# A change to a kernel

A Trainium2 kernel in raw Bass. Each change is traced through the code before it is run; then its result is given, and at the end why.

## The inputs

From the reference program:

~~~python
kernel_name = 'mk_adj_preln_d4_adj_r2_d3ea9e'
~~~

The reference program's inputs, by name, type and shape:

~~~text
x: float32 [8, 1024, 256]
adj: float32 [8, 1024, 1024]
L0_gnn_Wq_w: float32 [256, 256]
L0_gnn_Wq_b: float32 [256]
L0_gnn_Wk_w: float32 [256, 256]
L0_gnn_Wk_b: float32 [256]
L0_gnn_Wv_w: float32 [256, 256]
L0_gnn_Wv_b: float32 [256]
L1_gnn_w: float32 [256, 256]
L2_gnn_W: float32 [256, 512]
L3_gnn_Wv: float32 [256, 256]
L3_gnn_bv: float32 [256]
L3_gnn_aw: float32 [512, 1]
L3_gnn_ab: float32 [1]
L3_gnn_Wk: float32 [3, 256, 256]
L3_gnn_bk: float32 [3, 256]
~~~

## The kernel

This version passes the check below. Parts that the changes do not touch are left out, as marked.

~~~python
from contextlib import ExitStack
import concourse.bass as bass
from concourse import mybir
F32 = mybir.dt.float32
F32R = mybir.dt.float32r
ALU = mybir.AluOpType
ACT = mybir.ActivationFunctionType
P = 128
B, N, D = 8, 1024, 256
NB = N // P
FB = D // P
CH = 512
BPC = CH // P
NT = NB * (N // CH)
NV = NT // 2
RW = D + 2
ACCS = 4
S_BANK = 4
HRING = 3
RING = 3
LN_EPS, DEG_EPS, SUM_EPS = 1e-5, 1e-6, 1e-12
LNS = 4 * NB
RES = 5 * NB
L0, L1, L2, L3A, L3B = (NB * k for k in range(5))
BLOCKS_PE = "O4 T0 O5 J0 T1 T2 J1 O6 T3 J2 T4 J3 O7 T5 J4 T6 J5"
BLOCKS_ACT = "N0 H0 N1 N2 R0 H1 N3 H2 R1 N4 H3 R2 N5 H4 R3 N6 H5 R4 H6 R5 N7 H7 R6 R7"
BLOCKS_DVE = ("X0 S0 X1 S1 X2 S2 H0 X3 S3 R0 H1 X4 S4 H2 R1 X5 S5 H3 X6 S6 R2 H4 R3 X7 S7 H5 R4 H6 R5 "
              "H7 R6 R7")
WEIGHTS_PE = ("O4 T0 O5 J0 T1 T2 J1 O6 T3 J2 T4 J3 I0 O7 T5 J4 T6 J5 G0 T7 J6 G1 J7 I1 G2 G3 V0 G4 V1 "
              "V2 G5 V3 G6 G7 V4 V5 V6 V7")
WEIGHTS_ACT = ("N0 H0 N1 N2 R0 H1 N3 H2 R1 N4 H3 R2 N5 H4 R3 N6 I0 H5 R4 H6 R5 E0 N7 H7 G0 R6 R7 E1 W0 "
               "I1 G1 E2 W1 G2 E3 W2 G3 E4 W3 G4 E5 G5 W4 E6 G6 W5 G7 E7 W6 K0 K1 K2 K3 W7 "
               "K4 K5 K6 K7")
WEIGHTS_DVE = ("X0 S0 X1 S1 X2 S2 H0 X3 S3 R0 H1 X4 S4 H2 R1 X5 S5 H3 X6 S6 R2 H4 R3 X7 S7 L0 H5 R4 H6 R5 L1 "
               "P0 H7 R6 L2 P1 R7 O0 L3 P2 O1 L4 P3 O2 O3 L5 P4 O4 L6 P5 O5 L7 P6 O6 P7 O7 Y0 Y1 Y2 Y3 "
               "Y4 Y5 Y6 Y7")
TAIL_PE = "E0 E1 T4 E2 T5 E3 J4 T6 J5 T7 F4 J6 F5 J7 F6 F7"
TAIL_ACT = "N4 N5 H4 N6 H5 R4 H6 N7 R5 H7 R6 R7"
TAIL_DVE = "X4 S4 X5 S5 X6 S6 X7 S7 H4 H5 R4 H6 R5 H7 R6 R7"
START = "t0 R0 t1 R1 R2 t2 R3 R4 t3 R5 R6 R7"
LAST_PE = "E0 E1 T0 E2 T1 E3 T2 F4 T3 F5 T4 F6 T5 F7 T6 O4 T7 O5 O6 O7"
LAST_DVE = "S0 S1 S2 H0 S3 H1 S4 H2 S5 H3 S6 H4 S7 H5 X0 X1 X2 X3 H6 H7 X4 X5 X6 X7"
def gnn_program(nc, x_d, adjT_d, Wq_d, Wk_d, bq_d, bk_d, WvT_d, bv_d, w1_d, w2_d,
                wv3T_d, bv3_d, aw_d, ab_d, wk2_d, wk10_d, bk3_d, out_d):
    ctx = ExitStack()
    with ctx:
        def sb(name, shape, dt=F32):
            return ctx.enter_context(nc.sbuf_tensor(name, shape, dt))
        def sem(name):
            return ctx.enter_context(nc.semaphore(name))
        KB = 1024
        base = -(-nc.sbuf_base // 32) * 32
        sb("slab", [P, 108 * KB // 4])
        def at(name, shape, dt, off):
            return nc.alloc_sbuf_tensor_at(name, shape, dt, offset=base + off)
        a_hi = at("a_hi", [P, NB, N], F32R, 0)
        a_lo = at("a_lo", [P, NB, N], F32R, 32 * KB)
        a_work = at("a_work", [P, NB, N], F32, 32 * KB)
        t_hi = at("t_hi", [P, FB, N], F32R, 64 * KB)
        t_lo = at("t_lo", [P, FB, N], F32R, 72 * KB)
        g1 = at("g1", [P, NB, D], F32, 64 * KB)
        si = at("si", [P, N], F32, 72 * KB)
        si2 = at("si2", [P, N], F32, 76 * KB)
        p_hi = at("p_hi", [P, RING, CH], F32R, 80 * KB)
        p_lo = at("p_lo", [P, RING, CH], F32R, 86 * KB)
        p_work = at("p_work", [P, RING, CH], F32, 86 * KB)
        own = at("own", [P, NB, D], F32, 80 * KB)
        ht_hi = at("ht_hi", [P, FB, N], F32R, 92 * KB)
        ht_lo = at("ht_lo", [P, FB, N], F32R, 100 * KB)
        wq_raw = at("wq_raw", [P, FB, D], F32, 0)
        wk_raw = at("wk_raw", [P, FB, D], F32, 2 * KB)
        wv_raw = at("wv_raw", [P, FB, D], F32, 4 * KB)
        w1_raw = at("w1_raw", [P, FB, D], F32, 6 * KB)
        wv3_raw = at("wv3_raw", [P, FB, D], F32, 8 * KB)
# ... lines 75 to 90 left out
        x = sb("x", [P, NB, D])
        r_hi = [sb(f"r{k}_hi", [P, NB, RW], F32R) for k in range(2)]
        r_lo = [sb(f"r{k}_lo", [P, NB, RW], F32R) for k in range(2)]
        adj_in = sb("adj_in", [P, 2, 2, CH])
        wm = [sb(f"wm_{s}", [P, FB, D], F32R) for s in ("hi", "lo")]
# ... lines 96 to 102 left out
        bk_row = sb("bk_row", [P, D])
# ... lines 104 to 118 left out
        den = sb("den", [P, NB])
        rden = sb("rden", [P, NB])
        ps = ctx.enter_context(nc.psum_tensor("ps", [P, 8, CH], F32))
# ... lines 122 to 136 left out
        res_done, res_read = sem("res_done"), sem("res_read")
        den_done, rden_done, x2_done, out_done = sem("den_done"), sem("rden_done"), sem("x2_done"), sem("out_done")
# ... lines 139 to 141 left out
        gh_done, g1_done, own_done = sem("gh_done"), sem("g1_done"), sem("own_done")
        ghi_done, glo_done = sem("ghi_done"), sem("glo_done")
        SETUP_BB = 2 + 2 + 1 + 2 * 5 + 5 + 2
        SETUP_V = SETUP_BB + FB * (2 * 3 + 3 + 2) + 4
        R_OF = {L0: 0, L1: 1, L2: 0, L3A: 1, L3B: 0}
        N_W = 15
        def tr_bank(l, j):
            return 7 if j % 2 == 0 or (l == 1 and j < BPC) else 5
        def pj_bank(l, j):
            return 6 if j % 2 == 0 or (l == 1 and j < BPC) else 4
        def last_use(bank, l, j):
            q = l * NB + j
            return next((p + 1 for p in range(q - 1, -1, -1) if bank(*divmod(p, NB)) == bank(l, j)), 0)
        T_BANKS = (7, 5, 7, 5)
        SI_BANKS = (0, 1)
        GH_BANKS = (2, 3) + (6, 4) * 3
        NEXT = 4
        def blk(j):
            return slice(j * P, (j + 1) * P)
        def pair(v):
            c, m = v // (NB // 2), v % (NB // 2) * 2
            return slice(m, m + 2), chunk(c)
        def chunk(c):
            return slice(c * CH, (c + 1) * CH)
        block = ctx.enter_context(nc.Block())
        @block.sync
        def _(sp):
            def halves(w):
                return w.rearrange("(a p) n -> p a n", p=P)
            for dst, src in (
                (wq_raw[:], halves(Wq_d)), (wk_raw[:], halves(Wk_d)), (wv_raw[:], halves(WvT_d)),
                (w1_raw[:], halves(w1_d)), (wv3_raw[:], halves(wv3T_d)), (wk2_raw[:], halves(wk2_d)),
                (w2_raw[:], halves(w2_d)), (wk10_raw[:], halves(wk10_d)),
                (bk3_raw[:], bk3_d.partition_broadcast(P)), (bv_row[:], bv_d.partition_broadcast(P)),
                (bq_raw[:], bq_d), (bk_raw[:], bk_d), (bv3_raw[:], bv3_d), (aw_raw[:], aw_d),
                (ab_raw[:], ab_d.partition_broadcast(P)),
            ):
                sp.dma_start(dst, src).then_inc(w_loaded, 16)
            def load_x(i):
                sp.dma_start(x_in[:], x_d[bass.ds(i, 1)].rearrange("b (j p) d -> p (b j) d", p=P)
                             if not isinstance(i, int) else
                             x_d[i].rearrange("(j p) d -> p j d", p=P)).then_inc(x_loaded, 16)
            def load_adj(i, s):
                c, pair_of = s % 8 // 4, s % 4
                src = adjT_d[i] if isinstance(i, int) else adjT_d[bass.ds(i, 1)]
                if isinstance(i, int):
                    src = src.rearrange("(a m p) n -> a p m n", m=2, p=P)[pair_of][:, :, chunk(c)]
                else:
                    src = src.rearrange("b (a m p) n -> a p (b m) n", m=2, p=P)[pair_of][:, :, chunk(c)]
                sp.dma_start(adj_in[:, s % 2], src).then_inc(adj_loaded[s % 2], 16)
            def freed(i, s):
                if s <= 9:
                    sp.wait_ge(mul_done, i * NT + 2 * (s - 1))
                    sp.sem_inc(passed_sp, 1)
                    sp.wait_ge(alo_done, i * NV + s - 1)
                else:
                    sp.wait_ge(mul3_done, i * NV + s - 9)
                sp.sem_inc(passed_sp, 1)
            def graph(i, more):
                for s in range(2, 8):
                    freed(i, s)
                    load_adj(i, s)
                sp.wait_ge(res_read, i * RES + L1)
                sp.sem_inc(passed_sp, 1)
                load_x(i + 1 if more else i)
                for s in range(8, 16):
                    freed(i, s)
                    load_adj(i, s)
                if more:
                    for s in range(16, 18):
                        freed(i, s)
                        load_adj(i + 1, s - 16)
            load_x(0)
            for s in range(2):
                load_adj(0, s)
            with sp.Fori(0, B - 1) as i:
                graph(i, True)
            graph(B - 1, False)
        @block.gpsimd
        def _(pool):
            gp = nc.gpsimd
            gp.memset(ident[:], 0.0).then_inc(setup_p, 1)
            gp.memset(minus_half[:], -0.5).then_inc(setup_p, 1)
            pool.wait_ge(setup_p, 2)
            gp.affine_select(out=ident[:], in_=ident[:], compare_op=ALU.not_equal, fill=1.0, base=0,
                             pattern=[[-1, P]], channel_multiplier=1).then_inc(setup_p, 1)
            pool.wait_ge(w_loaded, 16 * N_W)
            def rstds(i, l, j):
                q = l * NB + j + 1
                pool.wait_ge(mv_done, i * LNS + q)
                pool.sem_inc(passed_p, 1)
                gp.tensor_scalar(ve[:, j:j + 1], mv[:, j, 1:2], LN_EPS, 1.0, ALU.add, ALU.mult).then_inc(ve_done, 1)
                pool.wait_ge(ve_done, i * LNS + q)
                gp.tensor_tensor(rstd[:, j:j + 1], ve[:, j:j + 1], minus_half[:], ALU.pow).then_inc(rstd_done, 1)
                pool.wait_ge(rstd_done, i * LNS + q)
                pool.sem_inc(passed_p, 1)
                gp.tensor_scalar(nmr[:, j:j + 1], mv[:, j, 0:1], rstd[:, j:j + 1], -1.0,
                                 ALU.mult, ALU.mult).then_inc(nmr_done, 1)
            def split_adj(i, v):
                mb, n = pair(v)
                pool.wait_ge(ahi_done, i * NV + v + 1)
                gp.tensor_tensor(a_lo[:, mb, n], adj_in[:, v % 2], a_hi[:, mb, n].bitcast(F32),
                                 ALU.subtract).then_inc(alo_done, 1)
            def w_split(i, v):
                mb, n = pair(v)
                pool.wait_ge(whi_done, i * NV + v + 1)
                gp.tensor_tensor(a_lo[:, mb, n], a_work[:, mb, n], a_hi[:, mb, n].bitcast(F32),
                                 ALU.subtract).then_inc(wlo_done, 1)
            def split_g(i, j):
                pool.wait_ge(ghi_done, i * NB + j + 1)
                gp.tensor_tensor(r_lo[0][:, j, 0:D], g1[:, j], r_hi[0][:, j, 0:D].bitcast(F32),
                                 ALU.subtract).then_inc(glo_done, 1)
            for j in range(NB):
                rstds(0, 0, j)
            with pool.Fori(0, B) as i:
                for j in range(NB):
                    pool.wait_ge(h_done, i * LNS + j + 1)
                    gp.tensor_tensor(x_in[:, j], x_in[:, j], bv_row[:], ALU.add).then_inc(xb_done, 1)
                for v in range(NV):
                    split_adj(i, v)
                    if v >= NV // 2 and v < NV // 2 + 2:
                        rstds(i, 1, 2 * v - NB)
                        rstds(i, 1, 2 * v - NB + 1)
                for j in range(BPC, NB):
                    rstds(i, 1, j)
                for j in range(NB):
                    rstds(i, 2, j)
                for j in range(NB):
                    rstds(i, 3, j)
                for v in range(NV):
                    w_split(i, v)
                    if v == NV - 2:
                        for j in range(BPC):
                            split_g(i, j)
                for j in range(BPC, NB):
                    split_g(i, j)
                for j in range(NB):
                    rstds(i, NEXT, j)
        @block.scalar
        def _(act):
            sc = nc.scalar
            def norm(i, l, j):
                q = l * NB + j + 1
                act.wait_ge(nmr_done, i * LNS + q)
                if q > HRING:
                    act.wait_ge(tr_done, i * LNS + q - HRING)
                src = x_in if l in (0, NEXT) else x
                sc.activation(h[:, (q - 1) % HRING], src[:, j], ACT.Relu, bias=nmr[:, j:j + 1],
                              scale=rstd[:, j:j + 1]).then_inc(h_done, 1)
            def ht(i, l, j):
                act.wait_ge(tr_done, i * LNS + l * NB + j + 1)
                sc.copy(ht_hi[:, :, blk(j)],
                        ps[:, tr_bank(l, j), 0:D].rearrange("p (a n) -> p a n", a=FB)).then_inc(hthi_done, 1)
            def right(i, l, j):
                k = l % 2
                act.wait_ge(pj_done, i * LNS + l * NB + j + 1)
                if l == 2:
                    sc.copy(own[:, j], ps[:, pj_bank(l, j), D:2 * D])
                sc.copy(r_hi[k][:, j, 0:D], ps[:, pj_bank(l, j), 0:D]).then_inc(rhi_done, 1)
            def t_split(i, v):
                db, c = v // 2, v % 2
                act.wait_ge(tp_done, i * 4 + v + 1)
                sc.activation(t_hi[:, db, chunk(c)], ps[:, T_BANKS[v]], ACT.Identity,
                              bias=tc[:, db:db + 1]).then_inc(thi_done, 1)
            def weighed(i, t):
                c, m = divmod(t, NB)
                if m == NB - 1:
                    act.wait_ge(res_done, i * RES + (c + 1) * BPC)
                else:
                    act.wait_ge(pv_done, i * (NT - 2) + t - c + 1)
            def expo(i, t):
                m = t % NB
                act.wait_ge(s_done, i * NT + t + 1)
                if t >= RING:
                    weighed(i, t - RING)
                sc.activation(p_work[:, t % RING], ps[:, S_BANK + t % 2], ACT.Exp,
                              bias=g[:, m:m + 1]).then_inc(exp_done, 1)
            def p_split(i, t):
                act.wait_ge(mul_done, i * NT + t + 1)
                sc.copy(p_hi[:, t % RING], p_work[:, t % RING]).then_inc(phi_done, 1)
            def si_copy(i, c):
                act.wait_ge(si_done, i * 2 + c + 1)
                sc.copy(si[:, chunk(c)], ps[:, SI_BANKS[c]]).then_inc(si_read, 1)
                sc.mul(si2[:, chunk(c)], ps[:, SI_BANKS[c]], 0.2).then_inc(si_read, 1)
            def exp3(i, v):
                mb, n = pair(v)
                for m in range(mb.start, mb.stop):
                    act.wait_ge(leaky_done, i * NT + 2 * v + m - mb.start + 1)
                    sc.activation(a_work[:, m, n], a_work[:, m, n], ACT.Exp,
                                  bias=sj2[:, m:m + 1]).then_inc(e3_done, 1)
            def w_split(i, v):
                mb, n = pair(v)
                act.wait_ge(mul3_done, i * NV + v + 1)
                sc.copy(a_hi[:, mb, n], a_work[:, mb, n]).then_inc(whi_done, 1)
            def g1_copy(i, k):
                act.wait_ge(gh_done, i * NB + k + 1)
                sc.copy(g1[:, k], ps[:, GH_BANKS[k], 0:D]).then_inc(g1_done, 1)
            def g_split(i, j):
                act.wait_ge(res_read, i * RES + L3A + j + 1)
                sc.copy(r_hi[0][:, j, 0:D], g1[:, j]).then_inc(ghi_done, 1)
            act.wait_ge(setup_v, SETUP_V)
            AFTER = {8: [(norm, 0), (norm, 1)], 9: [(ht, 0)], 10: [(norm, 2), (ht, 1)],
                     11: [(norm, 3), (right, 0)], 12: [(ht, 2), (right, 1)],
                     13: [(ht, 3), (right, 2)], 14: [(right, 3)]}
            steps = {"N": norm, "H": ht, "R": right, "I": lambda i, l, c: si_copy(i, c),
                     "E": lambda i, l, v: exp3(i, v),
                     "W": lambda i, l, v: w_split(i, v), "G": lambda i, l, k: g1_copy(i, k),
                     "K": lambda i, l, j: g_split(i, j)}
            for j in range(NB):
                norm(0, 0, j)
                ht(0, 0, j)
            with act.Fori(0, B) as i:
                for what, j in START.split():
                    (t_split(i, int(j)) if what == "t" else right(i, 0, int(j)))
                expo(i, 0)
                for t in range(NT):
                    if t + 1 < NT:
                        expo(i, t + 1)
                    p_split(i, t)
                    for what, j in AFTER.get(t, ()):
                        what(i, 1, j)
                for l, order in ((1, TAIL_ACT), (2, BLOCKS_ACT), (3, WEIGHTS_ACT)):
                    for what, j in order.split():
                        steps[what](i, l, int(j))
                for j in range(NB):
                    norm(i, NEXT, j)
                    ht(i, NEXT, j)
                for c in range(2):
                    act.wait_ge(out_done, i * NB + (c + 1) * BPC)
                    act.dma_start(out_d[bass.ds(i, 1)].rearrange("b (c j p) d -> c p (b j) d", c=2, p=P)[c],
                                  x[:, c * BPC:(c + 1) * BPC]).then_inc(stored, 16)
            act.wait_ge(stored, 16 + 32 * B)
        @block.vector
        def _(dve):
            ve_ = nc.vector
            steps = [0]
            def link(ins):
                steps[0] += 1
                ins.then_inc(setup_v, 1)
                dve.wait_ge(setup_v, steps[0])
            def split(w, dst, src):
                link(ve_.tensor_copy(dst(w[0]), src))
                link(ve_.tensor_tensor(dst(w[1]), src, dst(w[0]).bitcast(F32), ALU.subtract))
            for k in range(2):
                ve_.memset(r_hi[k][:, :, D:D + 1].bitcast(F32), 1.0)
                ve_.memset(r_hi[k][:, :, D + 1:RW].bitcast(F32), 0.0)
                link(ve_.memset(r_lo[k][:, :, D:RW].bitcast(F32), 0.0))
            for w in wv + wk2:
                link(ve_.memset(w[:, :, D:RW].bitcast(F32), 0.0))
            link(ve_.memset(ui_full[:], 1.0))
            dve.wait_ge(w_loaded, 16 * N_W)
            for weights, raw in ((wv, wv_raw), (w1, w1_raw), (wk2, wk2_raw)):
                split(weights, lambda w: w[:, :, 0:D], raw[:])
            for weights, raw in ((w2, w2_raw), (wk10, wk10_raw)):
                split(weights, lambda w: w[:], raw[:])
            link(ve_.tensor_tensor(bk_two[:], bk3_raw[:, 0], bk3_raw[:, 1], ALU.add))
            link(ve_.tensor_tensor(bk_row[:], bk_two[:], bk3_raw[:, 2], ALU.add))
            link(ve_.tensor_tensor(bb[:, 0], bq_raw[:], bk_raw[:], ALU.mult))
            link(ve_.tensor_tensor(aws[:], aw_raw[:, 0], aw_raw[:, 1], ALU.add))
            link(ve_.tensor_tensor(bb[:, 1], bv3_raw[:], aws[:], ALU.mult))
            assert steps[0] == SETUP_BB
            dve.wait_ge(setup_pe, 1)
# ... lines 404 to 415 left out
            ve_.memset(u[:, 0, 0:1], 0.0).then_inc(stored, 16)
            assert steps[0] == SETUP_V, steps[0]
            def stats(i, l, j):
                q = l * NB + j + 1
                if l in (0, NEXT):
                    if j == 0:
                        dve.wait_ge(x_loaded, i * 16 + (16 if l == 0 else 32))
                elif l == 3:
                    dve.wait_ge(x2_done, i * NB + j + 1)
                else:
                    dve.wait_ge(res_read, i * RES + (l - 1) * NB + j + 1)
                src = x_in if l in (0, NEXT) else x
                ve_.bn_stats(bn[:, j], src[:, j]).then_inc(bn_done, 1)
                dve.wait_ge(bn_done, i * LNS + q)
                dve.sem_inc(passed_v, 1)
                ve_.bn_aggr(mv[:, j], bn[:, j]).then_inc(mv_done, 1)
            def ht(i, l, j):
                dve.wait_ge(hthi_done, i * LNS + l * NB + j + 1)
                ve_.tensor_tensor(ht_lo[:, :, blk(j)], ps[:, tr_bank(l, j), 0:D].rearrange("p (a n) -> p a n", a=FB),
                                  ht_hi[:, :, blk(j)].bitcast(F32), ALU.subtract).then_inc(htlo_done, 1)
            def right(i, l, j):
                k = l % 2
                dve.wait_ge(rhi_done, i * LNS + l * NB + j + 1)
                last = ps[:, pj_bank(l, j), D:D + 1]
                if l == 0:
                    ve_.tensor_scalar(g[:, j:j + 1], last, g0[:], None, ALU.add)
                if l == 3:
                    ve_.tensor_scalar(sj8[:, j:j + 1], last, s0[:], 0.8, ALU.add, ALU.mult)
                    ve_.tensor_scalar(sj2[:, j:j + 1], last, s0[:], 0.2, ALU.add, ALU.mult)
                ve_.tensor_tensor(r_lo[k][:, j, 0:D], ps[:, pj_bank(l, j), 0:D],
                                  r_hi[k][:, j, 0:D].bitcast(F32), ALU.subtract).then_inc(rlo_done, 1)
            def res0(i, j):
                dve.wait_ge(res_done, i * RES + L0 + j + 1)
                ve_.reciprocal(rden[:, j:j + 1], ps[:, j % ACCS, D:D + 1]).then_inc(rden_done, 1)
                if j == 0:
                    dve.wait_ge(stored, i * 32 + 16)
                dve.wait_ge(xb_done, i * NB + j + 1)
                dve.wait_ge(rden_done, i * 3 * NB + j + 1)
                ve_.scalar_tensor_tensor(out=x[:, j], in0=ps[:, j % ACCS, 0:D], scalar=rden[:, j:j + 1],
                                         in1=x_in[:, j], op0=ALU.mult, op1=ALU.add).then_inc(res_read, 1)
            def res1(i, j):
                dve.wait_ge(res_done, i * RES + L1 + j + 1)
                ve_.tensor_tensor(x[:, j], ps[:, j % ACCS, 0:D], x[:, j], ALU.add).then_inc(res_read, 1)
            def divide(i, a, j, op, eps, k):
                dve.wait_ge(res_done, i * RES + a + j + 1)
                ve_.tensor_scalar(den[:, j:j + 1], ps[:, j % ACCS, D:D + 1], eps, None, op).then_inc(den_done, 1)
                dve.wait_ge(den_done, i * 2 * NB + (k - 1) * NB + j + 1)
                ve_.reciprocal(rden[:, j:j + 1], den[:, j:j + 1]).then_inc(rden_done, 1)
                dve.wait_ge(rden_done, i * 3 * NB + k * NB + j + 1)
            def res2(i, j):
                divide(i, L2, j, ALU.max, DEG_EPS, 1)
                ve_.scalar_tensor_tensor(out=u[:, j % 2], in0=ps[:, j % ACCS, 0:D], scalar=rden[:, j:j + 1],
                                         in1=own[:, j], op0=ALU.mult, op1=ALU.add).then_inc(res_read, 1)
                dve.wait_ge(res_read, i * RES + L2 + j + 1)
                ve_.scalar_tensor_tensor(out=x[:, j], in0=u[:, j % 2], scalar=0.0, in1=x[:, j],
                                         op0=ALU.max, op1=ALU.add).then_inc(x2_done, 1)
            def res3a(i, j):
                divide(i, L3A, j, ALU.add, SUM_EPS, 2)
                ve_.scalar_tensor_tensor(out=g1[:, j], in0=ps[:, j % ACCS, 0:D], scalar=rden[:, j:j + 1],
                                         in1=g1[:, j], op0=ALU.mult, op1=ALU.add).then_inc(res_read, 1)
            def res3b(i, j):
                dve.wait_ge(res_done, i * RES + L3B + j + 1)
                ve_.scalar_tensor_tensor(out=u[:, j % 2], in0=ps[:, j % ACCS, 0:D], scalar=rden[:, j:j + 1],
                                         in1=own[:, j], op0=ALU.mult, op1=ALU.add).then_inc(res_read, 1)
                dve.wait_ge(res_read, i * RES + L3B + j + 1)
                ve_.scalar_tensor_tensor(out=x[:, j], in0=u[:, j % 2], scalar=0.0, in1=x[:, j],
                                         op0=ALU.max, op1=ALU.add).then_inc(out_done, 1)
            def adj_loads(i, s):
                dve.wait_ge(adj_loaded[s % 2], i * 128 + 16 * (s // 2 + 1))
            def product(i, t):
                c, m = divmod(t, NB)
                adj = adj_in[:, t // 2 % 2, t % 2]
                if t % 2 == 0:
                    mb, n = pair(t // 2)
                    adj_loads(i, t // 2)
                    ve_.tensor_copy(a_hi[:, mb, n], adj_in[:, t // 2 % 2]).then_inc(ahi_done, 1)
                dve.wait_ge(exp_done, i * NT + t + 1)
                ve_.tensor_tensor(p_work[:, t % RING], p_work[:, t % RING], adj, ALU.mult).then_inc(mul_done, 1)
            def p_split(i, t):
                dve.wait_ge(phi_done, i * NT + t + 1)
                ve_.tensor_tensor(p_lo[:, t % RING], p_work[:, t % RING],
                                  p_hi[:, t % RING].bitcast(F32), ALU.subtract).then_inc(plo_done, 1)
            def product3(i, v):
                mb, n = pair(v)
                adj_loads(i, NV + v)
                dve.wait_ge(e3_done, i * NT + 2 * v + 2)
                ve_.tensor_tensor(a_work[:, mb, n], a_work[:, mb, n], adj_in[:, v % 2],
                                  ALU.mult).then_inc(mul3_done, 1)
            def leaky(i, v):
                mb, n = pair(v)
                dve.wait_ge(rlo_done, i * LNS + 3 * NB + mb.stop)
                dve.wait_ge(si_read, i * 4 + (2 if v < NV // 2 else 4))
                for m in range(mb.start, mb.stop):
                    ve_.scalar_tensor_tensor(out=a_work[:, m, n], in0=si[:, n], scalar=sj8[:, m:m + 1],
                                             in1=si2[:, n], op0=ALU.add, op1=ALU.max).then_inc(leaky_done, 1)
            def own3(i, k):
                dve.wait_ge(g1_done, i * NB + k + 1)
                ve_.tensor_tensor(own[:, k], ps[:, GH_BANKS[k], D:2 * D], bk_row[:], ALU.add).then_inc(own_done, 1)
            AFTER = {8: [(stats, 0), (stats, 1)], 9: [(stats, 2), (ht, 0)], 10: [(stats, 3), (ht, 1)],
                     11: [(right, 0)], 12: [(ht, 2), (right, 1)], 13: [(ht, 3), (right, 2)],
                     14: [(right, 3)]}
            for j in range(NB):
                stats(0, 0, j)
                if j >= 2:
                    ht(0, 0, j - 2)
            ht(0, 0, NB - 2)
            ht(0, 0, NB - 1)
            def t_split(i, v):
                db, c = v // 2, v % 2
                dve.wait_ge(thi_done, i * 4 + v + 1)
                ve_.scalar_tensor_tensor(out=t_lo[:, db, chunk(c)], in0=ps[:, T_BANKS[v]],
                                         scalar=tc[:, db:db + 1], in1=t_hi[:, db, chunk(c)].bitcast(F32),
                                         op0=ALU.add, op1=ALU.subtract).then_inc(tlo_done, 1)
            with dve.Fori(0, B) as i:
                for what, j in START.split():
                    (t_split(i, int(j)) if what == "t" else right(i, 0, int(j)))
                product(i, 0)
                for t in range(NT):
# ... lines 534 to 536 left out
                    if t == NB:
                        for j in range(BPC):
                            res0(i, j)
                    for what, j in AFTER.get(t, ()):
                        what(i, 1, j)
                for l, res, order in ((1, res0, TAIL_DVE), (2, res1, BLOCKS_DVE), (3, res2, WEIGHTS_DVE)):
                    steps = {"X": res, "S": lambda i, j: stats(i, l, j), "H": lambda i, j: ht(i, l, j),
                             "R": lambda i, j: right(i, l, j), "L": leaky, "P": product3, "O": own3,
                             "Y": res3a}
                    for what, j in order.split():
                        steps[what](i, int(j))
                for what, j in LAST_DVE.split():
                    {"X": res3b, "S": lambda i, j: stats(i, NEXT, j),
                     "H": lambda i, j: ht(i, NEXT, j)}[what](i, int(j))
        @block.tensor
        def _(pe):
            mm = nc.tensor.matmul
            pe.wait_ge(w_loaded, 16 * N_W)
            pe.wait_ge(setup_v, SETUP_BB)
# ... lines 556 to 568 left out
            def three(out, a_hi_, a_lo_, b_hi, b_lo, first, last):
                mm(out, a_hi_, b_hi, start=first, stop=False)
                mm(out, a_hi_, b_lo, start=False, stop=False)
                return mm(out, a_lo_, b_hi, start=False, stop=last)
            def tr(i, l, j):
                q = l * NB + j
                pe.wait_ge(h_done, i * LNS + q + 1)
                if last_use(tr_bank, l, j):
                    pe.wait_ge(htlo_done, i * LNS + last_use(tr_bank, l, j))
                for fb in range(FB):
                    last = nc.tensor.transpose(ps[:, tr_bank(l, j), blk(fb)], h[:, q % HRING, blk(fb)], ident[:])
                last.then_inc(tr_done, 1)
            def pj(i, l, j):
                q = l * NB + j
                w = (wv, w1, w2, wk2)[l]
                width = w[0].shape[2]
                pe.wait_ge(htlo_done, i * LNS + q + 1)
                if last_use(pj_bank, l, j):
                    pe.wait_ge(rlo_done, i * LNS + last_use(pj_bank, l, j))
                for fb in range(FB):
                    last = three(ps[:, pj_bank(l, j), 0:width], ht_hi[:, fb, blk(j)], ht_lo[:, fb, blk(j)],
                                 w[0][:, fb], w[1][:, fb], fb == 0, fb == FB - 1)
                last.then_inc(pj_done, 1)
            def agg(i, a, m, j, wait=None):
                k = R_OF[a]
                n = a + j
                if m == 0 and n >= ACCS and n - L3A not in range(ACCS):
                    pe.wait_ge(res_read, i * RES + n - ACCS + 1)
                last = three(ps[:, j % ACCS, 0:RW], a_hi[:, m, blk(j)], a_lo[:, m, blk(j)],
                             r_hi[k][:, m], r_lo[k][:, m], m == 0, m == NB - 1)
                if m == NB - 1:
                    last.then_inc(res_done, 1)
            def group(i, a, m):
                if a == L3B:
                    pe.wait_ge(glo_done, i * NB + m + 1)
                else:
                    pe.wait_ge(rlo_done, i * LNS + a + m + 1)
                for j in range(BPC):
                    agg(i, a, m, j)
            def single(i, a, j):
                for m in range(NB):
                    agg(i, a, m, j)
            def score(i, t):
                c, m = divmod(t, NB)
                if t == 0:
                    pe.wait_ge(tlo_done, i * 4 + 4)
                    pe.wait_ge(rlo_done, i * LNS + NB)
                if t >= 2:
                    pe.wait_ge(exp_done, i * NT + t - 1)
                for db in range(FB):
                    last = three(ps[:, S_BANK + t % 2], t_hi[:, db, blk(m)], t_lo[:, db, blk(m)],
                                 ht_hi[:, db, chunk(c)], ht_lo[:, db, chunk(c)], db == 0, db == FB - 1)
                last.then_inc(s_done, 1)
            def weigh(i, t):
                c, m = divmod(t, NB)
                pe.wait_ge(plo_done, i * NT + t + 1)
                for j in range(BPC):
                    n = c * BPC + j
                    if m == 0 and n >= ACCS:
                        pe.wait_ge(res_read, i * RES + n - ACCS + 1)
                    last = three(ps[:, j, 0:RW], p_hi[:, t % RING, blk(j)], p_lo[:, t % RING, blk(j)],
                                 r_hi[0][:, m], r_lo[0][:, m], m == 0, m == NB - 1)
                    if m == NB - 1:
                        last.then_inc(res_done, 1)
                    elif j == BPC - 1:
                        last.then_inc(pv_done, 1)
            def run(i, l, a, order):
                f = {L0: L1, L1: L2, L3B: L3B}.get(a)
                for what, j in order.split():
                    j = int(j)
                    if what == "T":
                        tr(i, l, j)
                    elif what == "J":
                        pj(i, l, j)
                    elif what == "O":
                        single(i, a, j)
                    elif what == "F":
                        group(i, f, j)
                    elif what == "I":
                        si_product(i, j)
                    elif what == "G":
                        gh(i, j)
                    elif what == "V":
                        weighed(i, j)
                    else:
                        early(i, f, j)
            def early(i, a, j):
                if j == 0:
                    if a == L3B:
                        pe.wait_ge(glo_done, i * NB + BPC)
                    else:
                        pe.wait_ge(rlo_done, i * LNS + a + BPC)
                        pe.wait_ge(alo_done, i * NV + NV)
                for m in range(BPC):
                    agg(i, a, m, j)
            def t_product(i, v):
                db, c = v // 2, v % 2
                pe.wait_ge(htlo_done, i * LNS + NB)
                if v >= 2:
                    pe.wait_ge(tlo_done, i * 4 + v - 1)
                for fb in range(FB):
                    last = three(ps[:, T_BANKS[v]], wm[0][:, fb, blk(db)], wm[1][:, fb, blk(db)],
                                 ht_hi[:, fb, chunk(c)], ht_lo[:, fb, chunk(c)], fb == 0, fb == FB - 1)
                last.then_inc(tp_done, 1)
            def si_product(i, c):
                pe.wait_ge(htlo_done, i * LNS + 3 * NB + (c + 1) * BPC)
                pe.wait_ge(res_read, i * RES + L2 + BPC + SI_BANKS[c] + 1)
                for fb in range(FB):
                    last = three(ps[:, SI_BANKS[c]], wui[0][:, fb], wui[1][:, fb], ht_hi[:, fb, chunk(c)],
                                 ht_lo[:, fb, chunk(c)], fb == 0, fb == FB - 1)
                last.then_inc(si_done, 1)
            def gh(i, k):
                if k < 2:
                    pe.wait_ge(res_read, i * RES + L2 + BPC + GH_BANKS[k] + 1)
                elif k < 4:
                    pe.wait_ge(rlo_done, i * LNS + LNS + k - 3)
                else:
                    pe.wait_ge(own_done, i * NB + k - 1)
                for fb in range(FB):
                    last = three(ps[:, GH_BANKS[k]], ht_hi[:, fb, blk(k)], ht_lo[:, fb, blk(k)],
                                 wk10[0][:, fb], wk10[1][:, fb], fb == 0, fb == FB - 1)
                last.then_inc(gh_done, 1)
            def weighed(i, v):
                c = v // (NB // 2)
                if v == 0:
                    pe.wait_ge(own_done, i * NB + 2)
                    pe.wait_ge(si_read, i * 4 + 4)
                pe.wait_ge(wlo_done, i * NV + v + 1)
                for m in range(2 * v % NB, 2 * v % NB + 2):
                    for j in range(c * BPC, (c + 1) * BPC):
                        agg(i, L3A, m, j)
            AFTER = {8: [(tr, 0)], 9: [(tr, 1)], 10: [(pj, 0)], 11: [(tr, 2), (pj, 1)],
                     12: [(tr, 3), (pj, 2)], 13: [(pj, 3)]}
            for j in range(NB):
                tr(0, 0, j)
            with pe.Fori(0, B) as i:
                for what, j in START.split():
                    (t_product(i, int(j)) if what == "t" else pj(i, 0, int(j)))
                score(i, 0)
                score(i, 1)
                pe.wait_ge(rlo_done, i * LNS + NB)
                for t in range(NT):
                    if t + 2 < NT:
                        score(i, t + 2)
                    weigh(i, t)
                    for what, j in AFTER.get(t, ()):
                        what(i, 1, j)
                run(i, 1, L0, TAIL_PE)
                run(i, 2, L1, BLOCKS_PE + " F0 T7 J6 F1 F2 J7 F3 F4 F5 F6 F7")
                run(i, 3, L2, WEIGHTS_PE)
                pe.wait_ge(own_done, i * NB + NB)
                pe.wait_ge(si_read, i * 4 + 4)
                run(i, NEXT, L3B, LAST_PE)
def kernel(x, adj, L0_gnn_Wq_w, L0_gnn_Wq_b, L0_gnn_Wk_w, L0_gnn_Wk_b, L0_gnn_Wv_w, L0_gnn_Wv_b,
           L1_gnn_w, L2_gnn_W, L3_gnn_Wv, L3_gnn_bv, L3_gnn_aw, L3_gnn_ab, L3_gnn_Wk, L3_gnn_bk):
    import numpy as np
    import concourse.bacc as bacc
    from concourse.bass_utils import run_bass_kernel_spmd
    def col(v):
        return np.asarray(v).reshape(-1, P).T
    def row(v):
        return np.asarray(v).reshape(1, -1)
    Wk, W2 = np.asarray(L3_gnn_Wk), np.asarray(L2_gnn_W)
    arrays = {
        "x": x,
        "adjT": np.asarray(adj).transpose(0, 2, 1),
        "wq": L0_gnn_Wq_w, "wk": L0_gnn_Wk_w,
        "bq": col(L0_gnn_Wq_b), "bk": col(L0_gnn_Wk_b),
        "wvT": np.asarray(L0_gnn_Wv_w).T, "bv": row(L0_gnn_Wv_b),
        "w1": L1_gnn_w,
        "w2": np.concatenate([W2[:, D:].T, W2[:, :D].T], axis=1),
        "wv3T": np.asarray(L3_gnn_Wv).T, "bv3": col(L3_gnn_bv),
        "aw": np.asarray(L3_gnn_aw).reshape(2, FB, P).transpose(2, 0, 1), "ab": row(L3_gnn_ab),
        "wk2": Wk[2], "wk10": np.concatenate([Wk[1], Wk[0]], axis=1),
        "bk3": L3_gnn_bk,
    }
    nc = bacc.Bacc("TRN2", target_bir_lowering=False, num_devices=1)
    arrays = {f"{n}_dram": np.ascontiguousarray(a) for n, a in arrays.items()}
    args = [nc.dram_tensor(n, a.shape, mybir.dt.from_np(a.dtype), kind="ExternalInput").ap()
            for n, a in arrays.items()]
    out = nc.dram_tensor("out_dram", (B, N, D), F32, kind="ExternalOutput").ap()
    gnn_program(nc, *args, out)
    r = run_bass_kernel_spmd(nc, [arrays], core_ids=[0])
    return r.results[0]["out_dram"]
~~~

## The check

Each version is built for the chip and then run in the instruction-level simulator with its race detector on. The run must end, and the outputs must be finite and agree with the reference within bounds. A version can fail by a data race, a semaphore race, a deadlock, NaN or inf, wrong values, a read of memory that it has not written, or a refusal by the build. The simulator fills memory that was never written with NaN and refuses most reads of bytes that still belong to an earlier tile. The race detector takes semaphore waits and drains, with what follows from them, as order. Queue order serves between TensorE's matmuls and transposes, except in the row-tile case below; on another engine it does not order a compute instruction's write after an earlier compute instruction's read, whatever the distance. It also counts as data races, when nothing orders them, two engines on one PSUM bank and 32-partition quadrant, reads included; two matmuls from different row tiles of one tiling mode into one bank and quadrant; and two Pool instructions in which different Q7 cores both read or both write the same 16 partitions, the cores being counted from each operand's start partition. A wait on an engine's compute instruction covers its earlier compute instructions. Most reads of SBUF or PSUM bytes last written under another tensor's name are refused, padding included.

## Change 1, to the kernel above

~~~diff
--- before.py
+++ after.py
@@ -21,25 +21,27 @@
 LN_EPS, DEG_EPS, SUM_EPS = 1e-5, 1e-6, 1e-12
 LNS = 4 * NB
 RES = 5 * NB
+DEN = NB + 2
+RDEN = DEN + 2
 L0, L1, L2, L3A, L3B = (NB * k for k in range(5))
 BLOCKS_PE = "O4 T0 O5 J0 T1 T2 J1 O6 T3 J2 T4 J3 O7 T5 J4 T6 J5"
 BLOCKS_ACT = "N0 H0 N1 N2 R0 H1 N3 H2 R1 N4 H3 R2 N5 H4 R3 N6 H5 R4 H6 R5 N7 H7 R6 R7"
 BLOCKS_DVE = ("X0 S0 X1 S1 X2 S2 H0 X3 S3 R0 H1 X4 S4 H2 R1 X5 S5 H3 X6 S6 R2 H4 R3 X7 S7 H5 R4 H6 R5 "
               "H7 R6 R7")
-WEIGHTS_PE = ("O4 T0 O5 J0 T1 T2 J1 O6 T3 J2 T4 J3 I0 O7 T5 J4 T6 J5 G0 T7 J6 G1 J7 I1 G2 G3 V0 G4 V1 "
-              "V2 G5 V3 G6 G7 V4 V5 V6 V7")
+WEIGHTS_PE = ("O4 T0 O5 J0 T1 T2 J1 O6 T3 J2 T4 J3 I0 O7 T5 J4 T6 J5 G0 T7 J6 G1 J7 I1 G2 G3 G4 V0 G5 V1 "
+              "G6 V2 G7 V3 V4 V5 V6 V7")
 WEIGHTS_ACT = ("N0 H0 N1 N2 R0 H1 N3 H2 R1 N4 H3 R2 N5 H4 R3 N6 I0 H5 R4 H6 R5 E0 N7 H7 G0 R6 R7 E1 W0 "
-               "I1 G1 E2 W1 G2 E3 W2 G3 E4 W3 G4 E5 G5 W4 E6 G6 W5 G7 E7 W6 K0 K1 K2 K3 W7 "
-               "K4 K5 K6 K7")
+               "I1 G1 E2 W1 G2 E3 W2 G3 G4 E4 W3 E5 G5 W4 E6 G6 W5 E7 W6 G7 K0 K1 K2 K3 W7")
 WEIGHTS_DVE = ("X0 S0 X1 S1 X2 S2 H0 X3 S3 R0 H1 X4 S4 H2 R1 X5 S5 H3 X6 S6 R2 H4 R3 X7 S7 L0 H5 R4 H6 R5 L1 "
-               "P0 H7 R6 L2 P1 R7 O0 L3 P2 O1 L4 P3 O2 O3 L5 P4 O4 L6 P5 O5 L7 P6 O6 P7 O7 Y0 Y1 Y2 Y3 "
-               "Y4 Y5 Y6 Y7")
+               "P0 H7 R6 L2 P1 R7 L3 P2 L4 P3 L5 P4 L6 P5 L7 P6 P7 D0 Y0 Y1 Y2 Y3")
+WEIGHTS_POOL = "W0 W1 W2 W3 W4 W5 W6 K0 K1 K2 K3 W7 S0 S1 S2 B0 B1 K4 K5 K6 K7 S3 S4 S5 S6 S7"
 TAIL_PE = "E0 E1 T4 E2 T5 E3 J4 T6 J5 T7 F4 J6 F5 J7 F6 F7"
 TAIL_ACT = "N4 N5 H4 N6 H5 R4 H6 N7 R5 H7 R6 R7"
 TAIL_DVE = "X4 S4 X5 S5 X6 S6 X7 S7 H4 H5 R4 H6 R5 H7 R6 R7"
 START = "t0 R0 t1 R1 R2 t2 R3 R4 t3 R5 R6 R7"
-LAST_PE = "E0 E1 T0 E2 T1 E3 T2 F4 T3 F5 T4 F6 T5 F7 T6 O4 T7 O5 O6 O7"
-LAST_DVE = "S0 S1 S2 H0 S3 H1 S4 H2 S5 H3 S6 H4 S7 H5 X0 X1 X2 X3 H6 H7 X4 X5 X6 X7"
+LAST_PE = "T0 E0 T1 E1 T2 E2 T3 E3 F4 F5 T4 F6 T5 F7 T6 O4 T7 O5 O6 O7"
+LAST_ACT = "N0 N1 N2 H0 K4 K5 K6 K7 H1 N3 H2 N4 H3 N5 H4 N6 H5 N7 H6 H7"
+LAST_DVE = "S0 S1 S2 S3 S4 H0 D1 Y4 Y5 Y6 Y7 H1 S5 H2 S6 H3 S7 H4 H5 X0 X1 X2 X3 H6 H7 X4 X5 X6 X7"
 def gnn_program(nc, x_d, adjT_d, Wq_d, Wk_d, bq_d, bk_d, WvT_d, bv_d, w1_d, w2_d,
                 wv3T_d, bv3_d, aw_d, ab_d, wk2_d, wk10_d, bk3_d, out_d):
     ctx = ExitStack()
@@ -65,6 +67,7 @@
         p_lo = at("p_lo", [P, RING, CH], F32R, 86 * KB)
         p_work = at("p_work", [P, RING, CH], F32, 86 * KB)
         own = at("own", [P, NB, D], F32, 80 * KB)
+        g1_own = at("g1_own", [P, 3, NB, D], F32, 64 * KB)
         ht_hi = at("ht_hi", [P, FB, N], F32R, 92 * KB)
         ht_lo = at("ht_lo", [P, FB, N], F32R, 100 * KB)
         wq_raw = at("wq_raw", [P, FB, D], F32, 0)
@@ -247,6 +250,11 @@
                 pool.wait_ge(whi_done, i * NV + v + 1)
                 gp.tensor_tensor(a_lo[:, mb, n], a_work[:, mb, n], a_hi[:, mb, n].bitcast(F32),
                                  ALU.subtract).then_inc(wlo_done, 1)
+            def own3(i, c):
+                pool.wait_ge(g1_done, i * NB + (c + 1) * BPC)
+                k = slice(c * BPC, (c + 1) * BPC)
+                gp.tensor_tensor(own[:, k], own[:, k], bk_row[:].unsqueeze(1).broadcast_to([P, BPC, D]),
+                                 ALU.add).then_inc(own_done, 1)
             def split_g(i, j):
                 pool.wait_ge(ghi_done, i * NB + j + 1)
                 gp.tensor_tensor(r_lo[0][:, j, 0:D], g1[:, j], r_hi[0][:, j, 0:D].bitcast(F32),
@@ -268,15 +276,11 @@
                     rstds(i, 2, j)
                 for j in range(NB):
                     rstds(i, 3, j)
-                for v in range(NV):
-                    w_split(i, v)
-                    if v == NV - 2:
-                        for j in range(BPC):
-                            split_g(i, j)
-                for j in range(BPC, NB):
-                    split_g(i, j)
-                for j in range(NB):
-                    rstds(i, NEXT, j)
+                for what, j in WEIGHTS_POOL.split():
+                    if what == "S":
+                        rstds(i, NEXT, int(j))
+                    else:
+                        {"W": w_split, "B": own3, "K": split_g}[what](i, int(j))
         @block.scalar
         def _(act):
             sc = nc.scalar
@@ -335,7 +339,7 @@
                 sc.copy(a_hi[:, mb, n], a_work[:, mb, n]).then_inc(whi_done, 1)
             def g1_copy(i, k):
                 act.wait_ge(gh_done, i * NB + k + 1)
-                sc.copy(g1[:, k], ps[:, GH_BANKS[k], 0:D]).then_inc(g1_done, 1)
+                sc.copy(g1_own[:, 0:3:2, k], ps[:, GH_BANKS[k]].rearrange("p (a n) -> p a n", a=2)).then_inc(g1_done, 1)
             def g_split(i, j):
                 act.wait_ge(res_read, i * RES + L3A + j + 1)
                 sc.copy(r_hi[0][:, j, 0:D], g1[:, j]).then_inc(ghi_done, 1)
@@ -363,9 +367,8 @@
                 for l, order in ((1, TAIL_ACT), (2, BLOCKS_ACT), (3, WEIGHTS_ACT)):
                     for what, j in order.split():
                         steps[what](i, l, int(j))
-                for j in range(NB):
-                    norm(i, NEXT, j)
-                    ht(i, NEXT, j)
+                for what, j in LAST_ACT.split():
+                    steps[what](i, NEXT, int(j))
                 for c in range(2):
                     act.wait_ge(out_done, i * NB + (c + 1) * BPC)
                     act.dma_start(out_d[bass.ds(i, 1)].rearrange("b (c j p) d -> c p (b j) d", c=2, p=P)[c],
@@ -446,35 +449,43 @@
                                   r_hi[k][:, j, 0:D].bitcast(F32), ALU.subtract).then_inc(rlo_done, 1)
             def res0(i, j):
                 dve.wait_ge(res_done, i * RES + L0 + j + 1)
-                ve_.reciprocal(rden[:, j:j + 1], ps[:, j % ACCS, D:D + 1]).then_inc(rden_done, 1)
+                if j % BPC == 0:
+                    dve.wait_ge(res_done, i * RES + L0 + j + BPC)
+                    ve_.reciprocal(rden[:, j:j + BPC], ps[:, 0:ACCS, D]).then_inc(rden_done, 1)
+                    dve.wait_ge(rden_done, i * RDEN + j // BPC + 1)
                 if j == 0:
                     dve.wait_ge(stored, i * 32 + 16)
                 dve.wait_ge(xb_done, i * NB + j + 1)
-                dve.wait_ge(rden_done, i * 3 * NB + j + 1)
                 ve_.scalar_tensor_tensor(out=x[:, j], in0=ps[:, j % ACCS, 0:D], scalar=rden[:, j:j + 1],
                                          in1=x_in[:, j], op0=ALU.mult, op1=ALU.add).then_inc(res_read, 1)
             def res1(i, j):
                 dve.wait_ge(res_done, i * RES + L1 + j + 1)
                 ve_.tensor_tensor(x[:, j], ps[:, j % ACCS, 0:D], x[:, j], ALU.add).then_inc(res_read, 1)
-            def divide(i, a, j, op, eps, k):
-                dve.wait_ge(res_done, i * RES + a + j + 1)
-                ve_.tensor_scalar(den[:, j:j + 1], ps[:, j % ACCS, D:D + 1], eps, None, op).then_inc(den_done, 1)
-                dve.wait_ge(den_done, i * 2 * NB + (k - 1) * NB + j + 1)
+            def res2(i, j):
+                dve.wait_ge(res_done, i * RES + L2 + j + 1)
+                ve_.tensor_scalar(den[:, j:j + 1], ps[:, j % ACCS, D:D + 1], DEG_EPS, None,
+                                  ALU.max).then_inc(den_done, 1)
+                dve.wait_ge(den_done, i * DEN + j + 1)
                 ve_.reciprocal(rden[:, j:j + 1], den[:, j:j + 1]).then_inc(rden_done, 1)
-                dve.wait_ge(rden_done, i * 3 * NB + k * NB + j + 1)
-            def res2(i, j):
-                divide(i, L2, j, ALU.max, DEG_EPS, 1)
+                dve.wait_ge(rden_done, i * RDEN + 2 + j + 1)
                 ve_.scalar_tensor_tensor(out=u[:, j % 2], in0=ps[:, j % ACCS, 0:D], scalar=rden[:, j:j + 1],
                                          in1=own[:, j], op0=ALU.mult, op1=ALU.add).then_inc(res_read, 1)
                 dve.wait_ge(res_read, i * RES + L2 + j + 1)
                 ve_.scalar_tensor_tensor(out=x[:, j], in0=u[:, j % 2], scalar=0.0, in1=x[:, j],
                                          op0=ALU.max, op1=ALU.add).then_inc(x2_done, 1)
+            def divide(i, c):
+                k = slice(c * BPC, (c + 1) * BPC)
+                dve.wait_ge(res_done, i * RES + L3A + k.stop)
+                ve_.tensor_scalar(den[:, k], ps[:, 0:ACCS, D], SUM_EPS, None, ALU.add).then_inc(den_done, 1)
+                dve.wait_ge(den_done, i * DEN + NB + c + 1)
+                ve_.reciprocal(rden[:, k], den[:, k]).then_inc(rden_done, 1)
+                dve.wait_ge(rden_done, i * RDEN + 2 + NB + c + 1)
             def res3a(i, j):
-                divide(i, L3A, j, ALU.add, SUM_EPS, 2)
                 ve_.scalar_tensor_tensor(out=g1[:, j], in0=ps[:, j % ACCS, 0:D], scalar=rden[:, j:j + 1],
                                          in1=g1[:, j], op0=ALU.mult, op1=ALU.add).then_inc(res_read, 1)
             def res3b(i, j):
                 dve.wait_ge(res_done, i * RES + L3B + j + 1)
+                dve.wait_ge(own_done, i * 2 + j // BPC + 1)
                 ve_.scalar_tensor_tensor(out=u[:, j % 2], in0=ps[:, j % ACCS, 0:D], scalar=rden[:, j:j + 1],
                                          in1=own[:, j], op0=ALU.mult, op1=ALU.add).then_inc(res_read, 1)
                 dve.wait_ge(res_read, i * RES + L3B + j + 1)
@@ -508,9 +519,6 @@
                 for m in range(mb.start, mb.stop):
                     ve_.scalar_tensor_tensor(out=a_work[:, m, n], in0=si[:, n], scalar=sj8[:, m:m + 1],
                                              in1=si2[:, n], op0=ALU.add, op1=ALU.max).then_inc(leaky_done, 1)
-            def own3(i, k):
-                dve.wait_ge(g1_done, i * NB + k + 1)
-                ve_.tensor_tensor(own[:, k], ps[:, GH_BANKS[k], D:2 * D], bk_row[:], ALU.add).then_inc(own_done, 1)
             AFTER = {8: [(stats, 0), (stats, 1)], 9: [(stats, 2), (ht, 0)], 10: [(stats, 3), (ht, 1)],
                      11: [(right, 0)], 12: [(ht, 2), (right, 1)], 13: [(ht, 3), (right, 2)],
                      14: [(right, 3)]}
@@ -541,12 +549,11 @@
                         what(i, 1, j)
                 for l, res, order in ((1, res0, TAIL_DVE), (2, res1, BLOCKS_DVE), (3, res2, WEIGHTS_DVE)):
                     steps = {"X": res, "S": lambda i, j: stats(i, l, j), "H": lambda i, j: ht(i, l, j),
-                             "R": lambda i, j: right(i, l, j), "L": leaky, "P": product3, "O": own3,
-                             "Y": res3a}
+                             "R": lambda i, j: right(i, l, j), "L": leaky, "P": product3, "D": divide, "Y": res3a}
                     for what, j in order.split():
                         steps[what](i, int(j))
                 for what, j in LAST_DVE.split():
-                    {"X": res3b, "S": lambda i, j: stats(i, NEXT, j),
+                    {"D": divide, "Y": res3a, "X": res3b, "S": lambda i, j: stats(i, NEXT, j),
                      "H": lambda i, j: ht(i, NEXT, j)}[what](i, int(j))
         @block.tensor
         def _(pe):
@@ -683,7 +690,7 @@
                 elif k < 4:
                     pe.wait_ge(rlo_done, i * LNS + LNS + k - 3)
                 else:
-                    pe.wait_ge(own_done, i * NB + k - 1)
+                    pe.wait_ge(g1_done, i * NB + k - 1)
                 for fb in range(FB):
                     last = three(ps[:, GH_BANKS[k]], ht_hi[:, fb, blk(k)], ht_lo[:, fb, blk(k)],
                                  wk10[0][:, fb], wk10[1][:, fb], fb == 0, fb == FB - 1)
@@ -691,7 +698,7 @@
             def weighed(i, v):
                 c = v // (NB // 2)
                 if v == 0:
-                    pe.wait_ge(own_done, i * NB + 2)
+                    pe.wait_ge(g1_done, i * NB + 2)
                     pe.wait_ge(si_read, i * 4 + 4)
                 pe.wait_ge(wlo_done, i * NV + v + 1)
                 for m in range(2 * v % NB, 2 * v % NB + 2):
@@ -716,7 +723,7 @@
                 run(i, 1, L0, TAIL_PE)
                 run(i, 2, L1, BLOCKS_PE + " F0 T7 J6 F1 F2 J7 F3 F4 F5 F6 F7")
                 run(i, 3, L2, WEIGHTS_PE)
-                pe.wait_ge(own_done, i * NB + NB)
+                pe.wait_ge(g1_done, i * NB + NB)
                 pe.wait_ge(si_read, i * 4 + 4)
                 run(i, NEXT, L3B, LAST_PE)
 def kernel(x, adj, L0_gnn_Wq_w, L0_gnn_Wq_b, L0_gnn_Wk_w, L0_gnn_Wk_b, L0_gnn_Wv_w, L0_gnn_Wv_b,
~~~

### Trace

1. Hunks in order.
- Constants `DEN = 10`, `RDEN = 12`.
- Order strings: PE moves `G4`..`G7` earlier; ACT and DVE drop steps into `LAST_ACT` and `LAST_DVE`; `WEIGHTS_POOL` is new.
- `g1_own [P,3,NB,D]` at 64 KB, a new name over `g1`, `si`/`si2` and `own`.
- Pool `own3` adds `bk_row` to `own` in place and increments `own_done` twice per graph.
- The Pool tail follows `WEIGHTS_POOL`.
- `g1_copy` writes both halves of bank `GH_BANKS[k]` through `g1_own[:, 0:3:2, k]`.
- The ACT tail follows `LAST_ACT`.
- `res0` batches its reciprocal; `res2` is inlined; `divide` is per chunk; `res3a` loses its waits; `res3b` waits on `own_done`.
- DVE `own3` goes, with its `g1_done` wait.
- PE waits on `own_done` become waits on `g1_done`.

2. Counts. `den_done`: 8 from `res2` plus 2 from `divide` = 10. `rden_done`: 2 + 8 + 2 = 12. `res0` waits 1 and 2, `res2` waits 3..10, `divide` waits 11 and 12. `own_done` is waited at `i*2+1` and `i*2+2`. All totals agree with the constants.

3. Batched `res0`. At j=0 it waits `res_done >= 4`, which `weigh(7)` gives, and reads column `D` of banks 0..3. PE rewrites bank j in `weigh(8)` only after `res_read >= j+1`, a later DVE instruction that covers the reciprocal. At j=4 it waits for 8, given by `weigh(15)`; `early` E0 has n=8 and waits `res_read >= 5`, which is X4. One fp32 PSUM input on VectorE is legal. Closed.

4. Does the new order deadlock in layer 3?
- PE `G4` waits `g1_done >= 3`. ACT `G2` follows `E2 W1`; `E2` needs DVE `L2`, which needs `R5` and `si_read >= 2`; `W1` needs `P1`. None needs `V0`.
- `G5` needs ACT `G3`, after `W2`, hence `P2`, after `R7`. `G6` needs ACT `G4`, which follows PE `G4`.
- `G7` needs ACT `G5`, after `E5`, hence `L5`, which needs `si_read >= 4` from `I1`, already issued.
- ACT `K0` waits `res_read >= 25` (Y0). `D0` waits `res_done >= 28`, given by `V3`, whose own wait is on Pool `W3`.
- `V4` has n=28 and waits `res_read >= 25`. Pool `K0`..`K3` precede `W7`, as ACT `K0`..`K3` precede ACT `W7`. No cycle.

5. The last phase.
- PE waits `g1_done >= 8`, then `T0` needs ACT `N0`, hence Pool `S0`, hence DVE `S0` after `Y3`.
- Pool runs `S0 S1 S2 B0 B1`; `B1` needs ACT `G7`, issued earlier.
- DVE `H0` needs ACT `H0`, then `D1` waits `res_done >= 32` from `V7`.
- `E0` has n=32 and waits `res_read >= 29` (Y4), which follows DVE `H0`; `T0` now precedes `E0`, so this is met.
- ACT `N3` waits Pool `S3`, after Pool `K7`, after ACT `K7`, which is earlier in the ACT queue. `F4` needs `glo_done >= 5`.
- `T4` needs `N4`, after ACT `H2`, which needs `T2`. `O4` waits `res_read >= 33` (X0), which needs `F7` and DVE `H5`. `O5`..`O7` need X1..X3, placed before DVE `H6`.
Every wait is reachable.

6. PSUM after the removal of DVE `own3`. ACT is now the only reader of the G banks. `gh(4)` writes bank 6 after `g1_done >= 3`, the copy of k=2 from bank 6. `gh(7)` writes bank 4 after `g1_done >= 6`, the copy of k=5. `V0` writes banks 0..3 after `g1_done >= 2` and `si_read >= 4`. `D0` reads banks 0..3 before Y0, whose increment releases `V4`; `D1` likewise precedes Y4. Later use of banks 4 and 6 follows `g1_done >= 8`. No bank is shared unordered.

7. Write after read on `own`. The writer of `own[:, k]` in layer 3 is now ACT, and the earlier reader is DVE `res2(k)`. `g1_copy(k)` waits `gh_done`; `gh(0)` waits `res_read >= 16+4+2+1 = 23`, covering `res2` j=0..6, and `gh(1)` waits 24, covering j=7. Later `gh` calls follow in PE order. Pool `B0` and `B1` wait `g1_done >= 4` and `>= 8`, and `res3b` waits `own_done`. Ordered throughout.

8. The removed `g1_done` wait on DVE. Does `res3a(j)` still follow the write of `g1[:, j]`?
- Y0..Y3 stand behind the wait `res_done >= 28` in `D0`, from `V3`.
- PE before `V3` has passed `g1_done >= 6` in `gh(7)`, so Y0..Y3 are ordered.
- `D1` waits on `V7`, with `g1_done >= 6` known directly. Copies k=6 and k=7 need another chain: `V7` waits `wlo_done >= 8`, Pool `W7` waits `whi_done >= 8`, and ACT `W7` comes after ACT `G7`. A wait on an engine's compute instruction covers its earlier compute instructions, so Y6 and Y7 are ordered as well.

9. `rden` and `den` reuse. `D0` overwrites `rden[:, 0:4]`, read by `res2` much earlier, each followed by a DVE wait on `res_read`. `D1` writes columns 4..7 while Y0..Y3 read 0..3, which are disjoint. `res0` of the next graph writes columns 0..3 after `res3b` X7 waited on its own `res_read`. No hazard.

10. The new name. `g1_own` spans 3 × 8 × 256 × 4 = 24 KB, from 64 KB to 88 KB. Index 0 is 64..72 KB, the bytes of `g1`; index 2 is 80..88 KB, the bytes of `own`. The step of 4096 elements stays inside the row, so the addresses are right and the operand is legal. Who reads those bytes first, and under which name?
- `res3a(0)` reads `in1=g1[:, j]` with j=0. In the old code `sc.copy(g1[:, k], ...)` wrote them under `g1`. Now the last writer is `g1_copy` under `g1_own`, and nothing writes under `g1` before Y0 reads.
- Pool `own3` reads `own[:, k]`, whose bytes `g1_copy` last wrote under `g1_own`.
The check refuses most reads of bytes last written under another tensor's name.

11. Is that rule softened by the passing code's own aliases? `a_lo`/`a_work` and `p_lo`/`p_work` share bytes. Tracing them: `expo` writes `p_work`, which is read as `p_work`; `p_split` writes `p_lo`, which PE reads as `p_lo`. `leaky` writes `a_work` before `exp3` reads it; `w_split` writes `a_lo` before `agg` reads it. `right` at l=2 writes `own` before `res2` reads `own`. Each read matches the name of the last write, so those aliases give no exemption. The new access is the first to break the pattern.

12. Which read comes first? In graph 0, Y0 precedes ACT `K0`, which precedes Pool `K0`, which precedes `B0` in the Pool queue. So the read of `g1[:, 0]` by `res3a(0, 0)` is met first, on every schedule.

13. Weighing. Counts, bank order and wait chains close, and no build rule is touched on the printed lines; the broadcast of `bk_row` repeats along a free dimension only. The cross-name read is certain and occurs in the first graph, after steps that are all ordered. The forecast is a refused read of bytes last written under `g1_own`, at `res3a` reading `g1[:, 0]`, with `own3` next in line.

Verdict before the run: it reads memory that it has not written, or goes out of bounds (chance of passing: 6 in 100).

### Result

The version read memory that it had not written, or went out of bounds.

~~~text
RuntimeError: Attempt to read data for sbuf tensor g1_54 (id: 12) accessed memory that's potentially conflicting with
  - g1_own_61 (line 57, 
~~~

## Trying a fix

Step 10 found it: the message, cut after "line 57,", refuses a read of `g1` (`g1_54`, id 12) over bytes last written as `g1_own` (`g1_own_61`). The layer-3 accesses to `g1` and `own` need the `g1_own` name; the packed ACT copy can stay.

~~~diff
--- before.py
+++ after.py
@@ -254,9 +254,9 @@
                 pool.wait_ge(g1_done, i * NB + (c + 1) * BPC)
                 k = slice(c * BPC, (c + 1) * BPC)
-                gp.tensor_tensor(own[:, k], own[:, k], bk_row[:].unsqueeze(1).broadcast_to([P, BPC, D]),
+                gp.tensor_tensor(g1_own[:, 2, k], g1_own[:, 2, k], bk_row[:].unsqueeze(1).broadcast_to([P, BPC, D]),
                                  ALU.add).then_inc(own_done, 1)
             def split_g(i, j):
                 pool.wait_ge(ghi_done, i * NB + j + 1)
-                gp.tensor_tensor(r_lo[0][:, j, 0:D], g1[:, j], r_hi[0][:, j, 0:D].bitcast(F32),
+                gp.tensor_tensor(r_lo[0][:, j, 0:D], g1_own[:, 0, j], r_hi[0][:, j, 0:D].bitcast(F32),
                                  ALU.subtract).then_inc(glo_done, 1)
             for j in range(NB):
@@ -343,5 +343,5 @@
             def g_split(i, j):
                 act.wait_ge(res_read, i * RES + L3A + j + 1)
-                sc.copy(r_hi[0][:, j, 0:D], g1[:, j]).then_inc(ghi_done, 1)
+                sc.copy(r_hi[0][:, j, 0:D], g1_own[:, 0, j]).then_inc(ghi_done, 1)
             act.wait_ge(setup_v, SETUP_V)
             AFTER = {8: [(norm, 0), (norm, 1)], 9: [(ht, 0)], 10: [(norm, 2), (ht, 1)],
@@ -482,11 +482,11 @@
                 dve.wait_ge(rden_done, i * RDEN + 2 + NB + c + 1)
             def res3a(i, j):
-                ve_.scalar_tensor_tensor(out=g1[:, j], in0=ps[:, j % ACCS, 0:D], scalar=rden[:, j:j + 1],
-                                         in1=g1[:, j], op0=ALU.mult, op1=ALU.add).then_inc(res_read, 1)
+                ve_.scalar_tensor_tensor(out=g1_own[:, 0, j], in0=ps[:, j % ACCS, 0:D], scalar=rden[:, j:j + 1],
+                                         in1=g1_own[:, 0, j], op0=ALU.mult, op1=ALU.add).then_inc(res_read, 1)
             def res3b(i, j):
                 dve.wait_ge(res_done, i * RES + L3B + j + 1)
                 dve.wait_ge(own_done, i * 2 + j // BPC + 1)
                 ve_.scalar_tensor_tensor(out=u[:, j % 2], in0=ps[:, j % ACCS, 0:D], scalar=rden[:, j:j + 1],
-                                         in1=own[:, j], op0=ALU.mult, op1=ALU.add).then_inc(res_read, 1)
+                                         in1=g1_own[:, 2, j], op0=ALU.mult, op1=ALU.add).then_inc(res_read, 1)
                 dve.wait_ge(res_read, i * RES + L3B + j + 1)
                 ve_.scalar_tensor_tensor(out=x[:, j], in0=u[:, j % 2], scalar=0.0, in1=x[:, j],
~~~

Every layer-3 write and read of these bytes now carries the name `g1_own`, while `right` and `res2` keep `own` as a matching pair in layer 2. Addresses, shapes, counts and waits stay as they were. The `si` reads of `L5` to `L7` passed after earlier packed copies, so the gap between the two halves appears untouched. What remains is a race in the reordered tail that the early stop hid; the chains in steps 5 to 9 hold, which makes a pass likely. Chance of passing: 87 in 100.

The patched version passed the check.

The run confirms that one name for the layer-3 accesses ends the refusal, and that no race was hidden behind it; the patched version was not run on a chip. Addresses, waits and order are as before, so the patch only quiets the check. It gives up no part of the change and no overlap. Its three hunks, which touch five functions, were run together, so none is proven alone. Apart from its allocation, `g1` is no longer used in the printed lines.

## Why change 1 failed

The check states the rule: most reads of bytes last written under another tensor's name are refused. Before the change, `sc.copy(g1[:, k], ...)` on ACT wrote what `res3a` read as `g1`, and the DVE `own3` wrote `own` before `res3b` read it, so each read matched its last write.

By the code only the checker objects: the addresses coincide and the `g1_done` and `wlo_done` chains order each write before its read; a chip run was not made.

The trace in hindsight. Step 10 decided it. The message reporting `g1` agrees with step 12, which put Y0 ahead of Pool `B0`, though the printed part of it does not name the instruction. Step 13 puts `own3` next in line, but Y1 to Y3 read `g1` over bytes last written as `g1_own` in the same way, and they come before `B0`. The mismatch at the other site, `own3` reading `own[:, k]`, was not reached by the first run; the patched version reads `g1_own[:, 2, k]` there. That version changes no wait and no order string, so its pass in the simulator supports steps 2 to 9. Steps 3 and 11 passed over the left-out part of the DVE loop; the verdict did not rest on it.

To carry over. When a change adds a tensor over the bytes of existing ones and accesses them through it, list every reader of those bytes and compare the name it reads with the name of the last write; the check refuses most reads with a mismatch even when addresses and waits are right.
